# A change to a kernel

A Trainium2 kernel in raw Bass. Each change is traced through the code before it is run; then its result is given, and at the end why.

## The inputs

From the reference program:

~~~python
kernel_name = 'mk_recurrent_d1_jaxref_r4_ee35cf'
_drawn_inputs = setup_inputs
def setup_inputs(seed: int=0):
    np.random.seed(seed)
    _w = jnp.asarray
    def _L0_attn_setup():
        import jax, jax.numpy as jnp
        import numpy as np
        N_HEADS = 16
        ROPE_BASE = 10000.0
        def _rope(x):
            B, L, H, Dh = x.shape
            half = Dh // 2
            inv_freq = 1.0 / ROPE_BASE ** (jnp.arange(0, half, dtype=jnp.float32) / half)
            ang = jnp.arange(L, dtype=jnp.float32)[:, None] * inv_freq[None, :]
            cos = jnp.concatenate([jnp.cos(ang), jnp.cos(ang)], axis=-1).astype(x.dtype)
            sin = jnp.concatenate([jnp.sin(ang), jnp.sin(ang)], axis=-1).astype(x.dtype)
            cos = cos[None, :, None, :]
            sin = sin[None, :, None, :]
            x1, x2 = (x[..., :half], x[..., half:])
            rot = jnp.concatenate([-x2, x1], axis=-1)
            return x * cos + rot * sin
        key = jax.random.key(seed)
        k1, k2, k3 = jax.random.split(key, 3)
        B, L, D = (2, 512, 256)
        x = jax.random.normal(k1, (B, L, D), dtype=jnp.float32)
        w_qkv = jax.random.normal(k2, (3 * D, D), dtype=jnp.float32) * D ** (-0.5)
        w_out = jax.random.normal(k3, (D, D), dtype=jnp.float32) * D ** (-0.5)
        return {'x': x, 'w_qkv': w_qkv, 'w_out': w_out}
    _L0_attn_in = _L0_attn_setup()
    def _L0_ffn_setup():
        import jax, jax.numpy as jnp
        import numpy as np
        B, S, H, E, D = (4, 1024, 256, 8, 64)
        key = jax.random.key(seed)
        k0, k1, k2, k3, k4 = jax.random.split(key, 5)
        scale_h = 1.0 / np.sqrt(H)
        scale_d = 1.0 / np.sqrt(D)
        return {'x': jax.random.normal(k0, (B, S, H), dtype=jnp.float32), 'gate_w': jax.random.normal(k1, (E, H), dtype=jnp.float32) * scale_h, 'wg': jax.random.normal(k2, (E, H, D), dtype=jnp.float32) * scale_h, 'wu': jax.random.normal(k3, (E, H, D), dtype=jnp.float32) * scale_h, 'wd': jax.random.normal(k4, (E, D, H), dtype=jnp.float32) * scale_d}
    _L0_ffn_in = _L0_ffn_setup()
    _d = {'L0_attn_x': _L0_attn_in['x'], 'L0_attn_w_qkv': _L0_attn_in['w_qkv'], 'L0_attn_w_out': _L0_attn_in['w_out'], 'L0_ffn_gate_w': _L0_ffn_in['gate_w'], 'L0_ffn_wg': _L0_ffn_in['wg'], 'L0_ffn_wu': _L0_ffn_in['wu'], 'L0_ffn_wd': _L0_ffn_in['wd']}
    _x0 = _d['L0_attn_x']
    _d['L0_attn_x'] = jax.random.normal(jax.random.fold_in(jax.random.key(seed), 1), (2, 2048, 256), dtype=_x0.dtype)
    del _x0
    return _d
def setup_inputs(seed=0):
    import zlib
    import numpy as np
    out = dict(_drawn_inputs(seed))
    spreads = {}
    factors = {}
    for name, (base, spread) in spreads.items():
        noise = np.random.default_rng([zlib.crc32(name.encode()), seed]).standard_normal(out[name].shape)
        drawn = base * np.exp(spread * noise) if base else spread * noise
        out[name] = jnp.asarray(drawn.astype(out[name].dtype))
    for name, factor in factors.items():
        out[name] = (out[name] * factor).astype(out[name].dtype)
    return out
~~~

## The kernel

This version passes the check below. Parts that the changes do not touch are left out, as marked.

~~~python
import concourse.bass as bass
from concourse import mybir
from contextlib import ExitStack
def layer_kernel(nc, x_in, w_in, wout_in, wg_in, wu_in, wd_in, rope_in, ident_in, rank_in, out):
    F32, BF16, F32R = mybir.dt.float32, mybir.dt.bfloat16, mybir.dt.float32r
    ALU, ACT, AX = mybir.AluOpType, mybir.ActivationFunctionType, mybir.AxisListType
    B, L, D = 2, 2048, 256
    H, DH = 16, 16
    E, DE = 8, 64
    P = 128
    NT = B * L // P
    GT = 4
    NG = NT // GT
    W = GT * P
    KC = D // P
    KB = L // P
# ... lines 17 to 23 left out
    NF = NT + E - 1
# ... lines 25 to 27 left out
    def y_bank(i):
        return YB + i % 2 if i < NF - 1 else TBS[0]
# ... lines 30 to 32 left out
    FB = 3
    FP = 8
    NE = -(-NF // FP) * FP
    NF2 = -(-NF // 2)
    QK = 2 * D
    VG = D + E
    NPART = 2
    KR = 3 * DH
    KS = KR + NPART
    ABASE = 64
    HM = 2 * KC
    NM = NPART * HM
    NH = B * H
    QT = L // W
    SCALE = DH ** -0.5
    EPS = 1e-5
    NC = B * KC
    NR = 4
# ... lines 51 to 56 stand in the diff
    PVB = 3
    AB = 4
    AHEAD = KB + 6
    GROUPS = ((0, 1), (1, 2), (2, 4))
# ... lines 61 to 65 left out
    with ctx:
        def sb(name, shape, dt=F32):
            return ctx.enter_context(nc.sbuf_tensor(name, shape, dt))
        def sem(name):
            return ctx.enter_context(nc.semaphore(name))
        parts_d = nc.dram_tensor("parts_d", (NPART, 2, B * D, L), F32, kind="Internal").ap()
        onum_d = nc.dram_tensor("onum_d", (B * D, L), F32, kind="Internal").ap()
        orec_d = nc.dram_tensor("orec_d", (NH, L), F32, kind="Internal").ap()
        xs_d = nc.dram_tensor("xs_d", (NF * P, D), F32, kind="Internal").ap()
        ys_d = nc.dram_tensor("ys_d", (NF * P, D), F32, kind="Internal").ap()
        x_sb = sb("x_sb", [P, NT, D])
        v_sb = sb("v_sb", [P, NT, D])
        gate = sb("gate", [P, NT, D])
        turn = sb("turn", [P, NT, 2 * DH])
        ident = sb("ident", [P, P])
        before_b = sb("before_b", [P, P], BF16)
        ones_b = sb("ones_b", [P, P], BF16)
        rank = sb("rank", [P, E])
        sum_rows = sb("sum_rows", [P, P])
        mean = sb("mean", [P, NT])
        rstd = sb("rstd", [P, NT])
        shift_x = sb("shift_x", [P, NT])
# ... lines 88 to 95 stand in the diff
            for s in shape:
                n *= s
            words = n * (2 if dt == BF16 else 4) // 4
            flat = arena[:, at[0]:at[0] + words]
            at[0] += words
            assert at[0] <= ARENA
            if dt == BF16:
                flat = flat.bitcast(BF16)
            if len(shape) == 1:
                return flat
            names = "abcd"[:len(shape)]
            return flat.rearrange(f"p ({' '.join(names)}) -> p {' '.join(names)}", **dict(zip(names, shape)))
        w_sb = cut([KC, QK + VG])
        xnT = [cut([KC, W]) for _ in range(2)]
# ... lines 110 to 117 left out
        at[0] = 0
# ... lines 119 to 122 left out
        at[0] = 0
        wgu = cut([KC, E, 2 * DE])
        wd2 = cut([E, D])
        xs = [cut([FG, D]) for _ in range(XR)]
        xsT = [cut([KC, P]) for _ in range(XB)]
        inter = [cut([P]) for _ in range(2)]
        interT = [cut([P]) for _ in range(2)]
        ysb = [cut([FG, D]) for _ in range(XR)]
        assert at[0] <= HEADS_AT
        at[0] = HEADS_AT
        most = [cut([KB, len(GROUPS)]) for _ in range(2)]
        most_early = most[0].rearrange("p t c -> p (t c)")[:, 0:2 * KB].rearrange("p (t u) -> p t u", u=2)
        best_m = cut([KB])
# ... lines 136 to 142 stand in the diff
        hu = [turn[:, 20 + 2 * i:22 + 2 * i, :].rearrange("p t w -> p (t w)") for i in range(2)]
        prob = [cut([L]) for _ in range(2)]
        prob += [x_sb[:, i * KB // 2:(i + 1) * KB // 2, :].rearrange("p t d -> p (t d)") for i in range(2)]
        pst = [prob[i].rearrange("p (m t) -> p m t", m=NM) for i in range(2)]
        after_prob, at[0] = at[0], res_at
        res = [cut([2, D]) for _ in range(NR)]
        assert at[0] <= after_prob
        at[0] = after_prob
        vst = [cut([KB, 32]) for _ in range(2)]
        osb = [cut([W]) for _ in range(2)]
        zeros_at = at[0]
        zeros = cut([ZR, D])
        after_zeros, at[0] = at[0], zeros_at
# ... lines 156 to 163 left out
        at[0] = after_zeros
# ... lines 165 to 167 left out
        counts = cut([2 * E])
        tile_no = cut([NE])
        places = cut([FP])
        pos = cut([NT]).bitcast(mybir.dt.int32)
# ... lines 172 to 177 stand in the diff
        x_loaded = [sem(f"x_loaded{i}") for i in range(len(XCUT) - 1)]
        ident_loaded = sem("ident_loaded")
        first_loaded = sem("first_loaded")
        weights_loaded = sem("weights_loaded")
# ... lines 182 to 197 left out
        wo_loaded = sem("wo_loaded")
# ... lines 199 to 216 left out
        inter_ready = sem("inter_ready")
        inter_turned = sem("inter_turned")
        inter_out = sem("inter_out")
        down_staged = sem("down_staged")
# ... lines 221 to 223 left out
        gate_ready = sem("gate_ready")
# ... lines 225 to 228 left out
        a_loaded = [sem(f"a_loaded{i}") for i in range(2)]
        half_loaded = sem("half_loaded")
        e_scored = sem("e_scored")
        e_reduced = sem("e_reduced")
        a_scored = [sem(f"a_scored{i}") for i in range(len(GROUPS))]
# ... lines 234 to 239 stand in the diff
        loaded = [sem(f"loaded{i}") for i in range(2)]
        scored = [sem(f"scored{i}") for i in range(8)]
        exp_done = [sem(f"exp_done{i}") for i in range(8)]
# ... lines 243 to 275 left out
        from_one = [*pv_done, *exp_done, *o_out, *o_stored, *a_reduced, *spread_in, *rec_stored]
        counters_set = sem("counters_set")
        def past(n):
            return n + 1
# ... lines 280 to 282 left out
        def last_head(pi, s):
            return isinstance(pi, int) and pi == NP - 1 and s == 1
        def prob_of(pi, s, kb):
            return prob[kb % (2 if last_head(pi, s) else len(prob))]
        def b_bank(pi, s, kb, c):
            return LAST_BANKS[kb * QT + c] if last_head(pi, s) else BANKS[place_in_pair(s, kb, c)]
        def b_before(pi, s, kb, c):
            bank = b_bank(pi, s, kb, c)
            if last_head(pi, s):
                pairs, now = (NP - 1) * BANKS.count(bank), BANKS[:KB * QT] + LAST_BANKS[:kb * QT + c]
# ... lines 293 to 298 stand in the diff
            for i, (q_part, k_part) in enumerate(((0, 0), (0, 1), (1, 0))):
                at = base + i * DH
                eng.dma_start(qstack[at:at + DH, cols], parts_d[q_part, 0, rows, cols]).then_inc(done, 16)
                eng.dma_start(kstack[at:at + DH, cols], parts_d[k_part, 1, rows, cols]).then_inc(done, 16)
        @block.sync
        def _(sp):
            for i, (lo, hi) in enumerate(zip(XCUT, XCUT[1:])):
                sp.dma_start(x_sb[:, lo:hi, :], x_v[:, lo:hi, :]).then_inc(x_loaded[i], 16)
# ... lines 307 to 311 left out
            for p in range(NT // 2):
                b, t = divmod(p, KB // 2)
                sp.wait_ge(pt_out, 2 * p + 2)
                for m in range(NPART * 2):
                    a, qk = divmod(m, 2)
                    sp.dma_start(parts_d[a, qk, b * D:(b + 1) * D, t * 2 * P:(t + 1) * 2 * P].rearrange(
                        "(c p) t -> p c t", p=P),
                        pst[p % 2][:, m * KC:(m + 1) * KC, :]).then_inc(parts_stored[p % 2], 16)
                for i in range(2 * p, min(2 * p + 2, NF // ZR)):
                    clear_rows(i)
                if p == NT // 8 - 1:
# ... lines 323 to 325 left out
                    for base in (ABASE, 0):
                        stack_loads(sp, 0, qs[0], ks[0], base, half_loaded, slice(0, L // 2))
                if p == NT // 4 - 1:
                    for i in range(2):
                        sp.wait_ge(parts_stored[i], PSTORES * NT // 8)
                    stack_loads(sp, 0, qs[0], ks[0], ABASE, a_loaded[0], slice(L // 2, L))
                    stack_loads(sp, 0, qs[0], ks[0], 0, loaded[0], slice(L // 2, L))
# ... lines 333 to 348 left out
            def store_sums(head, s, pi):
                sp.wait_ge(o_out[s], past(pi + 1))
                sp.wait_ge(rec_stored[s], past(pi * 16))
# ... lines 352 to 364 left out
            def load_head(head, s):
                rows, m = slice(P - 2 * DH, P - DH), NC - 1
                sp.wait_ge(o_stored[s], past(16 * QT * NP))
                sp.dma_start(onum[rows, m, :], onum_d[head * DH:(head + 1) * DH, :]).then_inc(chunk_loaded, 16)
                sp.wait_ge(rec_stored[s], past(16 * NP))
                src = orec_d[head:head + 1, :].unsqueeze(1).to_broadcast([1, DH, L])
                sp.dma_start(orec[rows, :], src).then_inc(chunk_loaded, 16)
            def load_chunk(m, p0, p1):
                rows = slice(p0 * 2 * DH, p1 * 2 * DH)
# ... lines 374 to 376 left out
                for s in range(2):
                    sp.wait_ge(o_stored[s], past(16 * QT * (m * CP + p1)))
                sp.dma_start(onum[rows, m, :], onum_d[m * P + rows.start:m * P + rows.stop, :]).then_inc(chunk_loaded, 16)
                for s in range(2):
                    sp.wait_ge(rec_stored[s], past(16 * (m * CP + p1)))
                src = orec_d[heads, :].unsqueeze(1).to_broadcast([(p1 - p0) * 2, DH, L])
                sp.dma_start(orec[rows, :], src).then_inc(chunk_loaded, 16)
# ... lines 384 to 397 left out
            def load_experts():
# ... lines 399 to 403 left out
                for half in range(2):
                    for i in range(2):
                        rows = wd2[half * DE:(half + 1) * DE, :, :].rearrange("p (c i) d -> p c i d", i=2)
                        sp.dma_start(rows[:, :, i, :], wd_in[i * DE:(i + 1) * DE, :, :]).then_inc(expert_weights, 16)
# ... lines 408 to 415 left out
            def pair(pi, between=None):
                for s in range(2):
                    n = pi * 2 + s
                    known = isinstance(n, int)
                    if not known or n + 1 < NH:
                        shift(n + 1, 1 - s)
                    if not known or n + 3 < NH:
                        sp.wait_ge(a_scored[-1], n * KB + KB)
# ... lines 424 to 430 left out
                    if known and n == NH - 2:
                        for i in range(2):
                            sp.wait_ge(pv_done[i], past((NH - 1) * NB2))
# ... lines 434 to 440 left out
            for pi in range(FB - 1):
# ... lines 442 to 446 left out
            pair(FB - 1, experts)
            for m in range(NC):
                peeled = 2 * (m == NC - 1)
                with sp.Fori(max(m * CP, FB), (m + 1) * CP - peeled) as pi:
                    pair(pi)
# ... lines 452 to 457 stand in the diff
            load_chunk(NC - 1, 0, CP - 1)
            pair(NP - 1)
            for n in range(1, B * ENDT, 2):
                sp.wait_ge(res_ready[n % NR], n // NR + 1)
                sp.dma_start(out_v[:, 2 * n:2 * n + 2, :], res[n % NR]).then_inc(res_stored[n % NR], 16)
        @block.scalar
        def _(act):
            act.dma_start(ident[:], ident_in).then_inc(ident_loaded, 16)
# ... lines 466 to 472 stand in the diff
                nc.scalar.activation(tmp[:, 3, ts], tmp[:, 2, ts], ACT.Sqrt).then_inc(std_ready, 1)
            def normal(t):
                if t % GT == 0:
                    act.wait_ge(norm_ready, max(k for k in range(len(XCUT) - 1) if XCUT[k] <= t) + 1)
                ins = nc.scalar.activation(gate[:, t, :], x_sb[:, t, :], ACT.Identity, bias=shift_x[:, t:t + 1],
                                           scale=rstd[:, t:t + 1])
                if t % GT == GT - 1:
                    ins.then_inc(xn_ready, 1)
# ... lines 481 to 484 left out
            def xt_copy(n, i):
# ... lines 486 to 488 left out
                nc.scalar.copy(xnT[n % 2][:, :, i * 2 * P:(i + 1) * 2 * P],
                               ps[:, 4, :].rearrange("p (k t) -> p k t", k=KC)).then_inc(xt_out, 1)
            def qkv_copy(t):
# ... lines 492 to 495 left out
                nc.scalar.copy(qk_s[t % GT], ps[:, o, :])
                nc.scalar.copy(v_sb[:, t:t + 1, :], ps[:, o + 1, 0:D].unsqueeze(1))
                nc.scalar.copy(logits[:, t, :], ps[:, o + 1, D:VG]).then_inc(qkv_out, 1)
            def high_part(t):
# ... lines 500 to 503 left out
                nc.scalar.copy(pst[p % 2][:, 0:HM, half * P:(half + 1) * P].bitcast(F32R),
                               ps[:, 5, :].rearrange("p (m t) -> p m t", m=HM)).then_inc(hi_out, 1)
# ... lines 506 to 529 left out
            def sums_out(s, pi):
                act.wait_ge(pv_done[1], past(pi * KB + (s + 1) * NB2))
                act.wait_ge(spread_in[s], past(pi * 16))
                act.wait_ge(o_stored[s], past(pi * (16 * QT)))
                nc.scalar.copy(osb[s], ps[:, PVB, :]).then_inc(o_out[s], 1)
            def turned_out(i):
# ... lines 536 to 538 left out
                nc.scalar.copy(xsT[i % XB], ps[:, TBS[i % 2], 0:D].rearrange("p (k t) -> p k t", k=KC)).then_inc(xs_out, 1)
            def experts():
# ... lines 541 to 543 left out
                sums_out(1, FB - 1)
                for j in range(NF2 + 3):
                    for i in (2 * j - 6, 2 * j - 5):
                        if 0 <= i < NF:
# ... lines 548 to 551 left out
                            nc.scalar.activation(ysb[g % XR][:, z, :], ps[:, y_bank(i), 0:D], ACT.Silu).then_inc(y_out, 1)
                    for i in (2 * j, 2 * j + 1):
                        if i + 2 < NF:
                            turned_out(i + 2)
                        if i < NF:
                            act.wait_ge(hid_done, i + 1)
                            if i >= 2:
                                act.wait_ge(inter_ready, i - 1)
                            nc.scalar.activation(hr[i % 2], ps[:, EB + i % 2, 0:DE], ACT.Relu).then_inc(relu_done, 1)
                nc.scalar.activation(table_in[:, 1:2], table_in[:, 0:1], ACT.Exp)
            def exps(pi, s, first):
                for kb in range(KB):
                    slots = 2 if last_head(pi, s) and kb >= 2 else len(prob)
                    if not (isinstance(pi, int) and pi * 2 * KB + s * KB + kb < slots):
                        act.wait_ge(pv_done[kb % 2], past(pi * KB + (s * NB2 + kb // 2 + 1 - slots // 2)))
                    for c in range(QT):
                        bank = b_bank(pi, s, kb, c)
# ... lines 569 to 574 stand in the diff
                        if kb == 1 and c == (2 if last_head(pi, s) else 1) and not first:
                            sums_out(1 - s, pi - 1 + s)
            exps(0, 0, True)
            exps(0, 1, False)
            for pi in range(1, FB):
# ... lines 580 to 582 left out
            exps(FB, 0, True)
            exps(FB, 1, False)
            with act.Fori(FB + 1, NP - 1) as pi:
# ... lines 586 to 596 left out
        def _(dve):
            base, count = [0], [0]
            def link(ins, wait=True):
                count[0] += 1
                ins.then_inc(dve_step, 1)
                if wait:
                    dve.wait_ge(dve_step, base[0] + count[0])
            def statistics(lo, hi):
                for t in range(lo, hi):
                    nc.vector.bn_stats(stats[:, t, :], x_sb[:, t, :]).then_inc(stats_done, 1)
            def moments(k):
                ts = slice(XCUT[k], XCUT[k + 1])
# ... lines 609 to 615 left out
                nc.vector.scalar_tensor_tensor(out=tmp[:, 2, ts], in0=tmp[:, 0, ts], scalar=0.25, in1=tmp[:, 1, ts],
                                               op0=ALU.mult, op1=ALU.add).then_inc(var_ready, 1)
            def inverse(k):
# ... lines 619 to 621 left out
                nc.vector.scalar_tensor_tensor(out=shift_x[:, ts], in0=mean[:, ts], scalar=-1.0, in1=rstd[:, ts],
                                               op0=ALU.mult, op1=ALU.mult).then_inc(norm_ready, 1)
            dve.wait_ge(counters_set, 1)
            nc.vector.memset(table_in[:, 0:1], 0.0).then_inc(table_set, 1)
            for k in range(2):
# ... lines 627 to 630 left out
                if k == 0:
                    for j in range(GT):
                        ins = nc.vector.tensor_scalar(gate[:, j, :], x_sb[:, j, :], mean[:, j:j + 1], rstd[:, j:j + 1],
                                                      ALU.subtract, ALU.mult)
                    ins.then_inc(xn_ready, 1)
# ... lines 636 to 641 left out
            def rotate(t):
# ... lines 643 to 647 left out
                nc.vector.tensor_tensor(rab[t % 2].rearrange("p (h w d) -> p h w d", w=2, d=DH),
                                        qk_s[t % GT].rearrange("p (h o d) -> p h o d", o=1, d=DH).to_broadcast(full),
                                        turn[:, t:t + 1, :].rearrange("p o (w d) -> p o w d", w=2).to_broadcast(full),
                                        ALU.mult).then_inc(rotated, 1)
# ... lines 652 to 658 left out
            def reduce_early(n, t, u):
                dve.wait_ge(e_scored, n + 1)
                nc.vector.tensor_reduce(most_early[:, t, u:u + 1], ps[:, 6:8, :], AX.XY, ALU.max).then_inc(e_reduced, 1)
# ... lines 662 to 691 left out
            def reduce(t, head_slot, tile, u):
                lo, hi = GROUPS[u]
                dve.wait_ge(a_scored[u], t + (1 - KB))
                if hi - lo == 1:
                    nc.vector.tensor_reduce(most[head_slot][:, tile, u:u + 1], ps[:, AB + lo, :], AX.X,
                                            ALU.max).then_inc(a_reduced[u], 1)
                else:
                    nc.vector.tensor_reduce(most[head_slot][:, tile, u:u + 1], ps[:, AB + lo:AB + hi, :], AX.XY,
                                            ALU.max).then_inc(a_reduced[u], 1)
            def cut_maxima(k, head, head_slot, slot_before=None, uses=None):
                if k == 0:
                    if isinstance(head, int) and head == 0:
                        dve.wait_ge(e_reduced, NU)
                    else:
                        for u in range(len(GROUPS)):
                            dve.wait_ge(a_reduced[u], past(head * KB))
# ... lines 708 to 721 left out
            def route(ins):
                routed[0] += 1
                ins.then_inc(route_step, 1)
                dve.wait_ge(route_step, routed[0])
            def choose():
                full = [P, NT, E]
                dve.wait_ge(rows_zeroed, 16 * (NF // ZR))
# ... lines 729 to 732 left out
                nc.vector.tensor_tensor(won, hit, best_l.unsqueeze(2).to_broadcast(full), ALU.is_equal).then_inc(won_ready, 1)
            def experts_of_tiles(k):
                end = ends[(E.bit_length() - 1) % 2][:, E:2 * E - 1]
                by_8 = expert_f.rearrange("p (g z) -> p g z", z=FP)
                if k == 0:
                    dve.wait_ge(off_ready, 1)
                    route(nc.vector.tensor_tensor(past_end, tile_no.unsqueeze(2).to_broadcast([P, NE, E - 1]),
                                                  end.unsqueeze(1).to_broadcast([P, NE, E - 1]), ALU.is_ge))
                elif k == 1:
                    route(nc.vector.tensor_reduce(expert_f, past_end, AX.X, ALU.add))
                elif k == 2:
                    route(nc.vector.tensor_tensor(by_8, by_8, places.unsqueeze(1).to_broadcast([P, NE // FP, FP]), ALU.mult))
                elif k == 3:
                    route(nc.vector.tensor_reduce(packed_f, by_8, AX.X, ALU.add))
                elif k == 4:
# ... lines 748 to 751 left out
            for t in range(KB, AHEAD):
# ... lines 753 to 757 left out
            def invert(s, n):
                dve.wait_ge(spread_in[s], past(n * 16))
                nc.vector.reciprocal(spread[s], spread[s]).then_inc(rec_ready[s], 1)
            def step(pi, last_pair, s, kb):
                g = pi * (2 * KB) + (s * KB + kb)
                ahead = kb + AHEAD - KB
                coming = not (last_pair and s == 1)
                if kb == 1 and isinstance(pi, int) and pi < FB and pi + s:
                    experts_of_tiles(pi * 2 + s - 1)
# ... lines 767 to 773 stand in the diff
                        if isinstance(pi, int) and pi < FB:
                            if 0 <= k < CUTS:
                                cut_maxima(k, pi * 2 + (s + 1), 1 - s, s, (pi + 1) * 64)
                        elif k == 0:
                            for v in range(len(GROUPS)):
                                dve.wait_ge(a_reduced[v], past((pi * 2 + (s + 1)) * KB))
                            nc.vector.tensor_reduce(best_m, most[1 - s], AX.X, ALU.max).then_inc(best_ready, 1)
                        elif k == 2:
                            dve.wait_ge(low_ready, pi * 2 + (s + 1 - 2 * FB))
                            dve.wait_ge(shift_loaded[s], (pi + 1) * 64)
                            nc.vector.transpose(mrow, mpart).then_inc(mrow_ready, 1)
            def pair(pi, last_pair):
                for s in range(2):
                    for kb in range(KB):
                        step(pi, last_pair, s, kb)
            def experts():
                for j in range(NF2 + 1):
                    for i in (2 * j, 2 * j + 1):
                        if i >= NF:
                            continue
                        dve.wait_ge(relu_done, i + 1)
                        nc.vector.tensor_tensor(hu[i % 2], hr[i % 2], ps[:, EB + i % 2, DE:2 * DE], ALU.mult).then_inc(hu_ready, 1)
# ... lines 796 to 798 left out
                        nc.vector.tensor_tensor(inter[j % 2][:, i % 2 * DE:(i % 2 + 1) * DE], hu[i % 2], hr[i % 2],
                                                ALU.mult).then_inc(inter_ready, 1)
                    if j >= 1:
# ... lines 802 to 804 left out
                        nc.vector.tensor_copy(interT[(j - 1) % 2], ps[:, PVB, 0:P]).then_inc(inter_out, 1)
            for pi in range(FB):
# ... lines 807 to 817 left out
            link(nc.vector.reciprocal(prob[1][:, 0:W], ps[:, AB, :]))
            dve.wait_ge(o_out[1], past(NP))
            nc.vector.tensor_tensor(osb[1], osb[1], prob[1][:, 0:W], ALU.mult).then_inc(last_weighed, 1)
            for b in range(B):
                for i in range(ENDT):
                    n = b * ENDT + i
                    if n == 0:
                        dve.wait_ge(gate_ready, 16 * NT)
# ... lines 826 to 829 left out
                    link(nc.vector.tensor_tensor(res[n % NR], ps[:, n % 4, :].rearrange("p (t d) -> p t d", d=D),
                                                 gate[:, 2 * n:2 * n + 2, :], ALU.mult))
                    nc.vector.tensor_tensor(res[n % NR], res[n % NR], x_sb[:, 2 * n:2 * n + 2, :],
                                            ALU.add).then_inc(res_ready[n % NR], 1)
        @block.gpsimd
        def _(pool):
            for counter in from_one:
                pool.sem_inc(counter, 1)
            pool.sem_inc(counters_set, 1)
            def step(ins):
                done[0] += 1
                ins.then_inc(pool_step, 1)
                pool.wait_ge(pool_step, done[0])
            done = [0]
            TT = nc.gpsimd.tensor_tensor
            nc.gpsimd.memset(zeros, 0.0).then_inc(pads_zeroed, 1)
            step(nc.gpsimd.memset(ones_b[:], 1.0))
            step(nc.gpsimd.affine_select(before_b[:], ones_b[:], [[1, P]], ALU.is_gt, 0.0, base=0, channel_multiplier=-1))
            nc.gpsimd.iota(tile_no, [[1, NE]], base=0, channel_multiplier=0, allow_small_or_imprecise_dtypes=True)
# ... lines 849 to 854 stand in the diff
                ins = nc.gpsimd.memset(vst[s], 1.0)
            ins.then_inc(consts_ready, 1)
            pool.wait_ge(consts_ready, 1)
            pool.wait_ge(weights_loaded, 16 * NW)
            hd = DH // 2
            for lo, src in ((0, 0), (hd, 0), (2 * hd, hd), (3 * hd, 2 * hd)):
                nc.gpsimd.tensor_copy(turn[:, :, lo:lo + hd], rope[:, :, src:src + hd]).then_inc(turn_ready, 1)
            pool.wait_ge(ident_loaded, 16)
            nc.gpsimd.tensor_copy(sum_rows[:].rearrange("p (c i) -> p c i", i=32),
                                  ident[:, 0:P:32].unsqueeze(2).to_broadcast([P, QT, 32])).then_inc(sum_rows_ready, 1)
            pool.wait_ge(turn_ready, 4)
            pool.wait_ge(sum_rows_ready, 1)
            for i in range(2):
                for lo in (32, ABASE + 32):
                    nc.gpsimd.memset(ks[i][lo:lo + 32, :], -1.0).then_inc(first_ones, 1)
            pool.wait_ge(first_ones, 4)
            def add_turned(t):
# ... lines 872 to 876 left out
                for a in range(2):
                    TT(out[:, :, a, :], turned[:, :, 0, a, :], turned[:, :, 1, 1 - a, :], ALU.add).then_inc(rope_done, 1)
# ... lines 879 to 893 left out
            def assign():
# ... lines 895 to 899 left out
                step(nc.gpsimd.tensor_scalar(off, off, -2.0 ** 23, None, ALU.add))
                step(nc.gpsimd.tensor_copy(ends[0][:, E:], off))
                i, d = 0, 1
                while d < E:
                    step(TT(ends[1 - i][:, E:], ends[i][:, E:], ends[i][:, E - d:2 * E - d], ALU.add))
                    i, d = 1 - i, 2 * d
                step(TT(off, ends[i][:, E:], off, ALU.subtract))
                step(nc.gpsimd.tensor_scalar(off, off, float(P), -1.0, ALU.mult, ALU.add))
                TT(off, off, counts[:, 0:E], ALU.add).then_inc(off_ready, 1)
            def place(so_far):
# ... lines 910 to 912 left out
                step(TT(hit, so_far[:, KB:, :], off.unsqueeze(1).to_broadcast(full), ALU.add))
                step(TT(hit, hit, won, ALU.mult))
                for n in (4, 2):
                    step(TT(hit[:, :, 0:n], hit[:, :, 0:n], hit[:, :, n:2 * n], ALU.add))
                step(TT(pos_f.unsqueeze(2), hit[:, :, 0:1], hit[:, :, 1:2], ALU.add))
                step(nc.gpsimd.tensor_copy(pos, pos_f))
                pool.wait_ge(rows_zeroed, 16 * (NF // ZR))
                pool.wait_ge(xn_ready, NG)
            def scatter(lo, hi):
                for t in range(lo, hi):
# ... lines 923 to 926 left out
            def collect(lo, hi):
                if lo == 0:
                    for i in range(XR):
                        pool.wait_ge(y_stored[i], 16 * len(range(i, NF // FG, XR)))
                    pool.wait_ge(rows_sorted, 16 * NT)
                for t in range(lo, hi):
                    if t:
                        pool.wait_ge(gate_ready, 16 * t)
                    nc.gpsimd.indirect_dma_start(gate[:, t, :], None, ys_d,
                                                 bass.IndirectOffsetOnAxis(ap=pos[:, t:t + 1], axis=0)).then_inc(gate_ready, 16)
            def stage(b, j, s, pi):
                pool.wait_ge(o_out[s], past(pi))
                h = j * 2 + s
                pool.wait_ge(consts_ready, 1)
                nc.gpsimd.tensor_copy(vst[s][:, :, 1:1 + DH],
                                      v_sb[:, b * KB:(b + 1) * KB, bass.ds(h * DH, DH)]).then_inc(v_staged[s], 1)
            def stage_down():
                pool.wait_ge(expert_ready, 1)
                pool.wait_ge(expert_weights, 16 * 8)
                pool.wait_ge(v_staged[1], FB + 1)
                for i in range(1, NF, 2):
# ... lines 948 to 953 left out
                    if i > 1:
                        pool.wait_ge(down_staged, i // 2)
                    nc.gpsimd.tensor_copy(down_up[i // 2 % 2][DE:P, :].unsqueeze(1),
                                          wd2[DE:P, bass.ds(which, 1), :]).then_inc(down_staged, 1)
# ... lines 958 to 963 stand in the diff
                pool.wait_ge(mrow_ready, head)
                TT(mpart[:, 0:KB].bitcast(F32R), best_m, nothing, ALU.add).then_inc(high_ready, 1)
                pool.wait_ge(high_ready, n)
                TT(mpart[:, KB:2 * KB].bitcast(F32R), best_m, mpart[:, 0:KB], ALU.subtract).then_inc(low_ready, 1)
# ... lines 968 to 979 left out
            for pi in range(2, FB):
                for s in range(2):
                    stage(0, pi, s, pi)
            for s in range(2):
                stage(0, FB, s, FB)
            stage_down()
# ... lines 986 to 991 stand in the diff
            weigh(0)
            for m in range(2, NC):
# ... lines 994 to 999 stand in the diff
            cut_maxima(2 * NP - 1)
            pool.wait_ge(chunk_loaded, 16 * 2 * (NC + 1))
            nc.gpsimd.tensor_tensor(onum[0:P - DH, NC - 1, :], onum[0:P - DH, NC - 1, :], orec[0:P - DH, :],
                                    ALU.mult).then_inc(chunk_weighed, 1)
        @block.tensor
        def _(pe):
            pe.wait_ge(counters_set, 1)
            pe.wait_ge(ident_loaded, 16)
            for _ in range(WARM):
                nc.tensor.matmul(ps[:, 7, 0:P], ident[:], ident[:], start=True, stop=True)
            pe.wait_ge(first_loaded, 16)
            def turn_x(n, i):
# ... lines 1012 to 1014 left out
                for j in range(2 * i, 2 * i + 2):
                    for k in range(KC):
                        last = nc.tensor.transpose(ps[:, 4, (2 * k + j % 2) * P:(2 * k + j % 2 + 1) * P],
                                                   gate[:, n * GT + j, k * P:(k + 1) * P], ident[:])
                last.then_inc(xt_done, 1)
            def qkv(t, k):
# ... lines 1021 to 1027 left out
                nc.tensor.matmul(ps[:, o, :], xt, w_sb[:, k, 0:QK], start=(k == 0), stop=(k == KC - 1))
                last = nc.tensor.matmul(ps[:, o + 1, 0:VG], xt, w_sb[:, k, QK:QK + VG],
                                        start=(k == 0), stop=(k == KC - 1))
                if k == KC - 1:
# ... lines 1032 to 1039 left out
            def score_early(n, t, u):
                if n:
                    pe.wait_ge(e_reduced, n)
                else:
                    pe.wait_ge(half_loaded, 16 * 2 * LOADS)
                if n == HB:
                    pe.wait_ge(a_loaded[0], 16 * LOADS)
                    pe.wait_ge(loaded[0], 16 * LOADS)
                for h, base in enumerate((ABASE, 0)):
                    last = nc.tensor.matmul(ps[:, 6 + h, :], qs[0][base:base + KR, t * P:(t + 1) * P].bitcast(F32R),
                                            ks[0][base:base + KR, (2 * u + h) * W:(2 * u + h + 1) * W].bitcast(F32R),
                                            start=True, stop=True)
                last.then_inc(e_scored, 1)
            def spin(n, bank):
                for _ in range(n):
                    nc.tensor.matmul(ps[:, bank, 0:D], ident[:], x_sb[:, 0, :], start=True, stop=True)
# ... lines 1056 to 1076 left out
                early_score(t, 1)
            spin(SPIN, 0)
            for t in range(NT, NT + LAG):
                early_score(t, 0)
# ... lines 1081 to 1092 stand in the diff
                bank = b_bank(pi, s, kb, c)
                pe.wait_ge(exp_done[bank], past(b_before(pi, s, kb, c)))
                if last_head(pi, s) and kb * QT + c < QT:
                    pe.wait_ge(a_reduced[GROUP_OF[c]], past(NH * KB - KB))
                at = ABASE if last_head(pi, s) and c % 2 else 0
                nc.tensor.matmul(ps[:, bank, :], ks[s][at:at + KS, kb * P:(kb + 1) * P].bitcast(F32R),
                                 qs[s][at:at + KS, c * W:(c + 1) * W].bitcast(F32R), start=True, stop=True).then_inc(scored[bank], 1)
            def weigh_values(n, lo, hi):
                pi, in_pair = divmod(n, 2 * KB)
                s, kb = divmod(in_pair, KB)
                if kb == 0 and lo == 0:
                    pe.wait_ge(v_staged[s], pi + 1)
                    pe.wait_ge(o_out[1 - s], past(pi + s))
                if lo == 0:
                    for c in range(1, QT):
                        pe.wait_ge(exp_done[b_bank(pi, s, kb, c)], past(b_before(pi, s, kb, c) + 1))
                for c in range(QT):
                    last = nc.tensor.matmul(ps[32 * c:32 * (c + 1), PVB, lo:hi], vst[s][:, kb, :],
                                            prob_of(pi, s, kb)[:, c * W + lo:c * W + hi],
                                            start=(kb == 0 and lo == 0), stop=(kb == KB - 1 and hi == W))
                if hi == W:
                    last.then_inc(pv_done[kb % 2], 1)
            def weigh_behind(p, first):
# ... lines 1116 to 1118 left out
                if place == 0:
                    weigh_values(step, 0, W)
                elif place == 3:
                    weigh_values(step + 1, 0, W // 2)
                elif place == 5:
                    weigh_values(step + 1, W // 2, W)
            pe.wait_ge(pt_out, NT)
            pe.wait_ge(qkv_out, NT)
            pe.wait_ge(a_loaded[1], 16 * LOADS)
            pe.wait_ge(e_reduced, NU)
            for t in range(KB, AHEAD):
                if t == AHEAD - 1:
                    pe.wait_ge(loaded[0], 16 * LOADS)
# ... lines 1132 to 1142 left out
            nc.tensor.matmul(ps[:, PVB, 0:E], before_b[:], own_b, start=True, stop=True)
            nc.tensor.matmul(ps[:, PVB, E:2 * E], ones_b[:], own_b, start=True, stop=True).then_inc(counts_done, 1)
            pe.wait_ge(counts_out, 1)
            score(0, 0, 0, QT - 1)
            def pair(pi, last_pair, hold=False):
                for s in range(2):
                    for kb in range(KB):
                        held_back = hold and s == 1 and kb == KB - 1
                        g = pi * (2 * KB) + (s * KB + kb)
                        ahead = kb + AHEAD - KB
                        with_a = (not last_pair or (s == 0 and ahead < KB)) and not (pi == FB and s == 0 and kb == 0)
                        with_b = not (held_back or (last_pair and s == 1 and kb == KB - 1))
                        a_slot = (s + 1 + ahead // KB) % 2
                        b_slot, b_pi = (s, pi) if kb < KB - 1 else (1 - s, pi + s)
                        if with_a and ahead % KB == 0:
                            pe.wait_ge(a_loaded[a_slot], (pi + 2) * (16 * LOADS))
                        if with_b and kb == KB - 1:
                            pe.wait_ge(loaded[b_slot], (pi + 1 + s) * (16 * LOADS))
                            pe.wait_ge(shift_loaded[b_slot], (pi + 1 + s) * 64 + 64 * last_head(b_pi, b_slot))
                        first = FB * 2 * KB if pi >= FB else 0
# ... lines 1163 to 1165 left out
                            load_word(kb - 2)
                            if kb == 2:
                                expert_of(0)
                        for c in range(QT):
# ... lines 1170 to 1176 stand in the diff
                                if c == QT - 1:
                                    weigh_values(g - (s == 0), 0, W)
                            elif held_back:
                                if c == 0:
                                    weigh_values(g - 1, 0, W)
                                elif c == QT - 1:
                                    open_experts()
                                    weigh_values(g, 0, W)
                            else:
                                weigh_behind((g + 1) * QT + c, first)
            def turn_sorted(i):
# ... lines 1188 to 1192 left out
                for k in range(KC):
                    last = nc.tensor.transpose(ps[:, TBS[i % 2], k * P:(k + 1) * P], xs[g % XR][:, z, k * P:(k + 1) * P], ident[:])
# ... lines 1195 to 1201 left out
            def open_experts():
                for c in range(QT):
                    pe.wait_ge(exp_done[b_bank(FB - 1, 1, KB - 1, c)], past(b_before(FB - 1, 1, KB - 1, c) + 1))
                turn_sorted(0)
            def open_heads():
                pe.wait_ge(loaded[0], (FB + 1) * (16 * LOADS))
                pe.wait_ge(shift_loaded[0], (FB + 1) * 64)
                pe.wait_ge(xs_out, NF)
                pe.wait_ge(hu_ready, NF)
# ... lines 1211 to 1213 left out
            def experts():
                pe.wait_ge(a_reduced[GROUP_OF[TBS[1] - AB]], past(FB * 2 * KB + AHEAD - KB))
                turn_sorted(1)
                pe.wait_ge(expert_weights, 16 * 8)
                for j in range(NF2 + 2):
# ... lines 1219 to 1232 left out
                    if 1 <= j <= NF2:
                        if j == 1:
                            pe.wait_ge(o_out[1], past(FB))
                        pe.wait_ge(inter_ready, min(2 * j, NF))
                        if j >= 2:
                            pe.wait_ge(inter_out, j - 1)
                        nc.tensor.transpose(ps[:, PVB, 0:P], inter[(j - 1) % 2], ident[:]).then_inc(inter_turned, 1)
                    if j == NF2 + 1:
                        open_heads()
                    if j >= 2:
                        if j == 2:
                            pe.wait_ge(a_reduced[GROUP_OF[YB - AB]], past(FB * 2 * KB + AHEAD - KB))
# ... lines 1245 to 1247 left out
                        for i in (2 * j - 4, 2 * j - 3):
                            if i >= NF:
                                continue
                            if i % 2:
                                pe.wait_ge(down_staged, i // 2 + 1)
                                rows, weights = slice(DE, P), down_up[i // 2 % 2][DE:P, :]
                            else:
                                rows, weights = slice(0, DE), wd2[0:DE, bass.ds(which[i], 1), :]
# ... lines 1256 to 1258 left out
                pe.wait_ge(y_out, NF)
# ... lines 1260 to 1270 left out
            for b in range(B):
                for i in range(ENDT):
                    n = b * ENDT + i
                    if n == 0:
                        pe.wait_ge(wo_loaded, 16)
                    if i == 0:
                        pe.wait_ge(chunk_weighed, KC * (b + 1))
                    if b == B - 1 and i == 0:
                        pe.wait_ge(last_stored, 16 * QT)
                    if n == 1:
                        pe.wait_ge(o_out[1], past(NP))
                        pe.wait_ge(sum_rows_ready, 1)
                        pe.wait_ge(exp_done[AB], past(LAST_BANKS.count(AB)))
                        nc.tensor.matmul(ps[:, AB, :], sum_rows[:], osb[1], start=True, stop=True).then_inc(sums_spread, 1)
                    if n == PVB:
                        pe.wait_ge(o_out[1], past(NP))
# ... lines 1287 to 1294 left out
def kernel(L0_attn_x, L0_attn_w_qkv, L0_attn_w_out, L0_ffn_gate_w, L0_ffn_wg, L0_ffn_wu, L0_ffn_wd):
# ... lines 1296 to 1299 left out
    def rows(a):
# ... lines 1301 to 1327 left out
~~~

## The check

Each version is built for the chip and then run in the instruction-level simulator with its race detector on. The run must end, and the outputs must be finite and agree with the reference within bounds. A version can fail by a data race, a semaphore race, a deadlock, NaN or inf, wrong values, a read of memory that it has not written, or a refusal by the build. The simulator fills memory that was never written with NaN and refuses most reads of bytes that still belong to an earlier tile.

## Change 1, to the kernel above

~~~diff
--- before.py
+++ after.py
@@ -51,6 +51,9 @@
     CP = NH // 2 // NC
     LOADS = 6
     CUTS = 4
+    BY_DIFF = (5, 13)
+    LOWEST = -3.0e38
+    DIFF_TILES = slice(3, 12, 8)
     NBB = 3
     SPIN = 4
     WARM = 20
@@ -88,8 +91,9 @@
         table_in = sb("table_in", [P, 3])
         qs = [sb(f"qs{i}", [P, L]) for i in range(2)]
         ks = [sb(f"ks{i}", [P, L]) for i in range(2)]
-        ARENA = 18800
+        ARENA = 18320
         arena = sb("arena", [P, ARENA])
+        minus_q = [sb(f"minus_q{i}", [P, 2, P]) for i in range(2)]
         at = [0]
         def cut(shape, dt=F32):
             n = 1
@@ -136,7 +140,7 @@
         mpart = cut([NPART * KB])
         mrow = cut([NPART * KB])
         spread = [cut([L // P]) for _ in range(2)]
-        wo_sb = cut([KC, D])
+        wo_sb = turn[:, 16:32, :].rearrange("p (k t) w -> p k (t w)", k=KC)
         res_at = at[0]
         down_up = [turn[:, i * 8:(i + 1) * 8, :].rearrange("p t w -> p (t w)") for i in range(2)]
         hr = [turn[:, 16 + 2 * i:18 + 2 * i, :].rearrange("p t w -> p (t w)") for i in range(2)]
@@ -172,6 +176,8 @@
         expert = cut([NE // FP]).bitcast(mybir.dt.int32)
         packed_f = cut([NE // FP])
         nothing = cut([KB])
+        lowest = cut([2])
+        over = turn[:, 0:16, :].rearrange("p t w -> p (t w)")
         ps = ctx.enter_context(nc.psum_tensor("ps", [P, 8, 512], F32))
         def bank_b(i):
             return ps[:, i, :].bitcast(BF16)
@@ -234,6 +240,10 @@
         a_reduced = [sem(f"a_reduced{i}") for i in range(len(GROUPS))]
         mrow_ready = sem("mrow_ready")
         best_ready = sem("best_ready")
+        minus_ready = sem("minus_ready")
+        lowest_set = sem("lowest_set")
+        pool_free = sem("pool_free")
+        diff_ready = sem("diff_ready")
         high_ready = sem("high_ready")
         low_ready = sem("low_ready")
         shift_loaded = [sem(f"shift_loaded{i}") for i in range(2)]
@@ -293,6 +303,8 @@
             else:
                 pairs, now = pi * PAIR_BUSES[bank], BANKS[:place_in_pair(s, kb, c)]
             return pairs + now.count(bank)
+        def by_difference(pi, kb):
+            return kb in BY_DIFF and not (isinstance(pi, int) and pi < FB)
         block = ctx.enter_context(nc.Block())
         def stack_loads(eng, head, qstack, kstack, base, done, cols=slice(0, L)):
             rows = bass.ds(head * DH, DH)
@@ -452,6 +464,8 @@
                 if m == 0:
                     for i in range(XR):
                         sp.wait_ge(y_stored[i], 16 * len(range(i, NF // FG, XR)))
+                    sp.wait_ge(inter_ready, NF)
+                    sp.dma_start(wo_sb, wout_in).then_inc(wo_loaded, 16)
                 if not peeled:
                     load_chunk(m, 0, CP)
             pair(NP - 2)
@@ -466,7 +480,6 @@
             act.dma_start(w_sb, w_in).then_inc(first_loaded, 16)
             for dst, src in ((rope, rope_in), (rank[:], rank_in)):
                 act.dma_start(dst, src).then_inc(weights_loaded, 16)
-            act.dma_start(wo_sb, wout_in).then_inc(wo_loaded, 16)
             def root(k):
                 ts = slice(XCUT[k], XCUT[k + 1])
                 act.wait_ge(var_ready, k + 1)
@@ -569,6 +582,9 @@
                         act.wait_ge(scored[bank], b_before(pi, s, kb, c) + 1)
                         nc.scalar.activation(prob_of(pi, s, kb)[:, c * W:(c + 1) * W], ps[:, bank, :], ACT.Exp,
                                              scale=SCALE).then_inc(exp_done[bank], 1)
+                        if c == 0 and by_difference(pi, kb - 1) and not (last_head(pi, 1) and (s == 1 or kb - 1 + AHEAD >= 2 * KB)):
+                            act.wait_ge(a_scored[0], pi * (2 * KB) + (s * KB + kb - 1 + AHEAD + 1 - KB))
+                            nc.scalar.activation(over, ps[:, AB, :], ACT.Relu).then_inc(a_reduced[0], 1)
                         if isinstance(pi, int) and pi == 0 and s == 0 and kb == 0 and c == 2:
                             act.wait_ge(counts_done, 1)
                             nc.scalar.copy(counts, ps[:, PVB, 0:2 * E]).then_inc(counts_out, 1)
@@ -767,7 +783,16 @@
                 if kb == 5:
                     invert(1 - s, pi + s)
                 for u in range(len(GROUPS)):
-                    if not last_pair or (s == 0 and ahead < KB):
+                    if by_difference(pi, kb) and u < 2 and (not last_pair or (s == 0 and ahead < KB)):
+                        if u:
+                            t = g + AHEAD
+                            dve.wait_ge(a_scored[1], t + (1 - KB))
+                            dve.wait_ge(a_reduced[0], past(t + (1 - KB)))
+                            dve.sem_inc(diff_ready, 1)
+                            nc.vector.tensor_tensor_reduce(over, ps[:, AB + 1, :], over, 1.0, LOWEST, ALU.add, ALU.max,
+                                                           most[(s + 1 + ahead // KB) % 2][:, ahead % KB, 1:2]
+                                                           ).then_inc(a_reduced[1], 1)
+                    elif not last_pair or (s == 0 and ahead < KB):
                         reduce(g + AHEAD, (s + 1 + ahead // KB) % 2, ahead % KB, u)
                     k = 2 * (ahead - KB) + u // 2
                     if u != 1 and coming:
@@ -849,6 +874,7 @@
             for z in range(FP):
                 nc.gpsimd.memset(places[:, z:z + 1], float(E ** z))
             nc.gpsimd.memset(nothing, 0.0)
+            nc.gpsimd.memset(lowest, LOWEST)
             for i in range(2):
                 nc.gpsimd.memset(held[i][:, 0:KB, :], 0.0)
             for s in range(2):
@@ -958,6 +984,17 @@
             def weigh(m):
                 pool.wait_ge(chunk_loaded, 16 * 2 * (m + 1))
                 nc.gpsimd.tensor_tensor(onum[:, m, :], onum[:, m, :], orec, ALU.mult).then_inc(chunk_weighed, 1)
+            def negate(j, s, tiles):
+                pool.wait_ge(down_staged, NF // 2)
+                pool.wait_ge(a_loaded[s], j * (16 * LOADS) + 16 * LOADS)
+                TT(most[s][:, tiles, 0:1], lowest[:, 0:1].unsqueeze(1).to_broadcast([P, len(range(KB)[tiles]), 1]),
+                   nothing[:, 0:1].unsqueeze(1).to_broadcast([P, len(range(KB)[tiles]), 1]), ALU.add).then_inc(lowest_set, 1)
+                pool.wait_ge(lowest_set, 2 * j + (s - 2 * FB))
+                pool.sem_inc(pool_free, 1)
+                rows = qs[s][ABASE:ABASE + KR, :].rearrange("p (t i) -> p t i", i=P)
+                nc.gpsimd.tensor_scalar(minus_q[s][ABASE:ABASE + KR, :, :].bitcast(F32R), rows[:, DIFF_TILES, :], -1.0, None,
+                                        ALU.mult).then_inc(minus_ready, 1)
+                pool.wait_ge(minus_ready, 2 * j + (s - 2 * FB))
             def cut_maxima(head):
                 n = head - 2 * FB
                 pool.wait_ge(best_ready, n)
@@ -986,6 +1023,9 @@
             for j in range(FB, 2 * CP - 1):
                 for s in range(2):
                     n = 2 * (j - FB) + s
+                    if n == 0:
+                        negate(FB, 1, slice(11, 12))
+                    negate(j + 1, s, DIFF_TILES)
                     collect(NT * n // (2 * (2 * CP - 1 - FB)), NT * (n + 1) // (2 * (2 * CP - 1 - FB)))
                     cut_maxima(2 * j + s + 1)
                     stage(0, j + 1, s, j + 1)
@@ -994,6 +1034,7 @@
                 b, first = divmod(m * CP, H // 2)
                 with pool.Fori(first, first + CP) as j:
                     for s in range(2):
+                        negate(j + b * (H // 2), s, DIFF_TILES)
                         cut_maxima((j + b * (H // 2)) * 2 + (s - 1))
                         stage(b, j, s, j + b * (H // 2))
                 weigh(m - 1)
@@ -1081,12 +1122,17 @@
                 turn_q(t - LAG)
                 early_score(t, 1)
                 spin(SPIN, 0)
-            def score_a(t, head_slot, tile, c):
+            def score_a(t, head_slot, tile, c, minus=None):
                 u = GROUP_OF[c]
                 if c == GROUPS[u][0]:
                     pe.wait_ge(a_reduced[u], past(t - KB))
+                less = minus is not None and c == 0
                 ins = nc.tensor.matmul(ps[:, AB + c, :], qs[head_slot][ABASE:ABASE + KR, tile * P:(tile + 1) * P].bitcast(F32R),
-                                       ks[head_slot][ABASE:ABASE + KR, c * W:(c + 1) * W].bitcast(F32R), start=True, stop=True)
+                                       ks[head_slot][ABASE:ABASE + KR, c * W:(c + 1) * W].bitcast(F32R), start=True, stop=not less)
+                if less:
+                    pe.wait_ge(minus_ready, minus)
+                    ins = nc.tensor.matmul(ps[:, AB, :], minus_q[head_slot][ABASE:ABASE + KR, tile // 8, :].bitcast(F32R),
+                                           ks[head_slot][ABASE:ABASE + KR, W:2 * W].bitcast(F32R), start=False, stop=True)
                 if c == GROUPS[u][1] - 1:
                     ins.then_inc(a_scored[u], 1)
             def score(pi, s, kb, c):
@@ -1170,7 +1216,8 @@
                             if with_b:
                                 score(b_pi, b_slot, (kb + 1) % KB, c)
                             if with_a:
-                                score_a(g + AHEAD, a_slot, ahead % KB, c)
+                                score_a(g + AHEAD, a_slot, ahead % KB, c,
+                                        pi * 2 + (s + 1 + ahead // KB - 2 * FB) if by_difference(pi, kb) else None)
                             if last_head(b_pi, b_slot) or last_head(pi, s):
                                 if s == 1 and kb == 0 and c == QT - 2:
                                     weigh_values(g - 1, 0, W)
~~~

### Trace

1. Hunks in order.
- Constants `BY_DIFF`, `LOWEST`, `DIFF_TILES`.
- ARENA 18800→18320; new `minus_q` (2 × [P,2,P]).
- `wo_sb` moves from the arena to `turn[:,16:32]`.
- `lowest` is cut, and `over` = `turn[:,0:16]`.
- Four new semaphores; `by_difference`.
- SP loads `wo_sb` after the m=0 loop; the early ACT load is removed.
- ACT writes Relu of bank AB into `over`, incrementing `a_reduced[0]`.
- DVE skips u=0 and replaces u=1 with `tensor_tensor_reduce`.
- Pool gets the `lowest` memset, `negate` and its calls.
- PE adds an accumulating matmul in AB for c=0.

2. Space. Words per partition: x_sb, v_sb, gate 24576; turn 1024; ident, sum_rows 256; before_b and ones_b 128; rank 8; mean, rstd, shift_x 96; table_in 3; qs, ks 8192; arena 18320; minus_q 512. That is 53115 words, 212460 bytes, against about 212,800. Small padding fits in the roughly 350 bytes left. The arena loses 512 words (wo) and gains 2 (lowest), so use falls by 510 and the limit by 480. It fits. Some early-phase cuts are left out; the head region already held a weight from the start, so the shift alone shows no new overlap.

3. Arithmetic. AB receives q·k0, start=True stop=False, then −q·k1 with start=False: same bank, same columns, so has_written makes the second add. Relu gives max(k0−k1,0); adding bank AB+1 (q·k1) gives max(k0,k1). It goes to column 1 of `most`; column 0 must hold LOWEST. For kb=5, ahead=11, tile 11, tile//8=1; for kb=13, ahead=19, tile 3, index 0. `DIFF_TILES` is 3 and 11 in that order. Shapes match: [48,2,128] both sides, partitions 64–111. `ks[W:2W]` is the c=1 block. The reduce has one PSUM input and one SBUF input, which is legal. Pool touches only SBUF.

4. Are the counts of `minus_ready` right? Pool runs heads 2FB+1, 2FB+2, …; waits are 2j+s−2FB: (FB,1)→1, (FB+1,0)→2, (FB+1,1)→3. The list loop ends at j+1=2CP−1=7; the Fori parts run 8–11 and 12–15, so the last head is 31. PE at pi=FB, s=0: kb=5 asks 1, kb=13 asks 2. For the last pair s=0 kb=5 the head is 31, count 25, met by negate(15,1). Tile 3 of head 2FB+1 is scored at pi=FB−1, by the ordinary reduce, hence `slice(11, 12)`. Consistent.

5. Does ACT fire exactly where DVE skips? ACT at kb=6 and 14 tests kb−1 = 5 and 13, waiting for g+AHEAD+1−KB, as DVE does. On the last pair, DVE takes the branch only for s=0, ahead<16: kb=5 only. ACT excludes s=1 and kb−1+22≥32: 5 gives 27, kept; 13 gives 35, excluded. Equal sets. Both use pi≥FB.

6. Can two engines incrementing `a_reduced[0]` confuse a wait? ACT's increment for t follows `a_scored[0]` for t, which PE issued after `a_reduced[0] >= past(t-KB)`, so every earlier increment has landed. DVE's increment for t+1 needs a score PE holds until ACT's. The increments are serial.

7. `over`. RAW: DVE waits `a_reduced[0] past(t+(1-KB))`, ACT's increment. WAR: the next Relu, eight tiles later, waits an `a_scored[0]` that PE reaches only after waiting `a_reduced[1]` for the earlier tile, incremented by the reading instruction. Against `down_up` in the same bytes: Pool wrote it before `negate`, which waits `down_staged` = 19 = NF//2; PE read it in `experts` ahead of these scores, and PE completes matmuls in program order, as the Trainium skill states. Ordered.

8. `most` column 0. Could Pool overwrite head H−2's values while DVE still reduces them? In both loops `negate` of H follows `cut_maxima(H-2)` on Pool, whose `best_ready` wait is on that reduction. For the first two, H=2FB+1 and H=2FB+2, heads 2FB−1 and 2FB were cut in DVE's pair FB−1, before DVE's `experts`; Pool has passed `stage_down`, whose slot reuse (waits left out) follows those. The visible part, PE's down matmuls needing `inter_ready`, supports this; the deciding wait line itself is left out. LOWEST reaches DVE through `lowest_set`, minus_ready, PE, a_scored.

9. `minus_q` and `qs`. Rewriting for H waits `a_loaded[s]` for H, and SP loads that only after `a_scored[-1]` covers all of head H−2, so PE's reads are finished. The DMA into `qs[s]` for the next head likewise follows a_scored, which follows minus_ready, so Pool's read is done. `lowest` and `nothing` are written before the `consts_ready` instruction, and each Q7 core reads only its own partitions.

10. Deadlock? negate(H) needs load H, made at SP n=H−3 after `shift(H-2)`, and cut(H−2) precedes negate(H) on Pool. At the chunk boundary, `load_chunk(0)` needs sums of head 2CP−1, hence B of head 2CP at kb=1; shift(2CP) is issued at n=2CP−1 from cut(2CP), in Pool step (CP−1,1), whose negate needs only the load at n=2CP−2. No cycle. ACT's wait at kb=6 c=0 comes after that exp; PE scores B(6,0), then A c=0, needing only a_reduced[0] and minus_ready. DVE then proceeds. Pool's `stage` finishes around kb=1 of the next head, before kb=13 needs the next negation.

11. `wo_sb` over turn 16–31 replaces hr and hu (16–23). SP waits `inter_ready` NF, the last instruction reading hr and hu. PE still waits `wo_loaded` 16, and only one DMA increments it. `rotate`'s reads of turn precede on DVE. `over` ends at tile 16, disjoint.

12. `pool_free` and `diff_ready` have no waiter, so neither can be met wrongly. `a_scored[0]` is still incremented once, now on the second matmul, so no reader meets bank AB mid-group.

13. Weighing: no fault is found. The riskiest access is Pool's LOWEST write into `most`, closed by `pool.wait_ge(best_ready, n)` one head earlier; the second is `over`, closed by PE's a_reduced[1] wait. What remains is the builder's acceptance of the new reduce and the arena lines left out. The forecast is a pass.

Verdict before the run: it passes the check (chance of passing: 77 in 100).

### Result

The version failed with a data race.

~~~text
RaceCondition: Serialization hazard (Pool instruction with Q7 core 4 reading SBUF partitions 64-79 then Pool instruction with Q7 core 0 reading SBUF partitions 64-79): the earlier instruction completes at semaphore $154 >= 64 and engine Pool has only waited for $154 >= 48 when the current instruction issues; two Q7 cores both reading, or both writing, the same 16 SBUF partitions at the same time can corrupt data and hang the Pool engine (seen on trn2 hardware). Make the Pool engine wait for the earlier instruction's completion before it issues the current one.
Earlier instruction:
I-6425 :  PL DMACopy out=[dt.float32@gate_set+768:[[8192, 128], [1, 256]]] in=[dt.float32@ys_d_set:[[256, 4992], [1, 256]], dt.int32@arena_set+18199:[[18320, 128], [1, 1]], R[Pool_last_index_6423]] queue=qPoolDynamic mode=Copy oob_is_err=True cce_op=AluOpType.bypass single_packet=False ant_dge_precooked=False  update:S[gate_ready]+=16
Current instruction:
I-6439 :  PL TensorScalarPtr out=[dt.float32r@minus_q1_set+16384:[[256, 48], [1, 256]]] in=[dt.float32@qs1_set+131456:[[2048, 48], [1024, 2], [1, 128]], -1] op0=AluOpType.mult reverse0=False op1=AluOpType.bypass reverse1=False apply_transpose=False is_tensor_scalar_addr=False is_scalar_tensor_tensor=False is_tensor_tensor_scan=False negate_second_output=False  update:S[minus_ready]++1
~~~

## Trying a fix

The message pairs two Pool instructions: the gather into `gate` at offset 768, which is tile 3, and the `tensor_scalar` of `negate` into `minus_q1`. `collect(0, 4)` runs at n = 0 and waits `16 * t` only before each gather, so its last wait is 48, while tile 3 lands at 64. At n = 1 `negate(FB + 2, 1, DIFF_TILES)` comes next, and its waits on `down_staged`, `a_loaded`, `lowest_set` say nothing of that DMA. The gather reads its offsets in `pos` with core 4 on partitions 64-79; the new operand starts at `ABASE` = 64, so core 0 reads those partitions. The added `negate` set this off. A repair must wait for the last gather of every batch before the next shifted read. The end of `collect` serves all eight batches, the last of which precedes the Fori calls.

~~~diff
--- before.py
+++ after.py
@@ -961,4 +961,5 @@
                     nc.gpsimd.indirect_dma_start(gate[:, t, :], None, ys_d,
                                                  bass.IndirectOffsetOnAxis(ap=pos[:, t:t + 1], axis=0)).then_inc(gate_ready, 16)
+                pool.wait_ge(gate_ready, 16 * hi)
             def stage(b, j, s, pi):
                 pool.wait_ge(o_out[s], past(pi))
~~~

Each batch now ends at `gate_ready` 16 * hi: 64 after the first, 512 after the last. No later increment can come before its wait, and a gather depends on nothing that Pool has yet to issue, so no cycle arises. Space does not change. The remaining risk is a fault hidden behind this one: an unwaited `stage` copy before the shifted read, though the `lowest_set` wait follows it on every core, or the new reduce. A pass is likelier. Chance of passing: 77 in 100.

The patched version passed the check.

The run confirms that the missing gather wait was the only fault this check found; it was not run on a chip. The patch cures it. It gives up the overlap of each batch's last gather with `cut_maxima` and `stage`, which start at partition 0. One name in the try is false: "`negate(FB + 2, 1, DIFF_TILES)`" should be `negate(FB + 1, 1, DIFF_TILES)`, since j = FB = 3. No other printed place needs mending.

## Why change 1 failed

The deciding rule is stated by the message: two Q7 cores may not both read the same 16 partitions unless Pool has waited for the earlier instruction. Cores are counted from the operand's start partition. The passing kernel has the same `collect`, but its printed Pool work beside it (`mpart`, `best_m`, `vst`) starts at 0, with the core map of `pos`; shifted starts came earlier.

The hazard is real on trn2. Whether this pair overlaps on a chip is unclear: the `lowest_set` wait requires all eight cores to finish a later instruction, but it does not count the gather's own completion.

The trace in hindsight. Step 9 stopped short: "each Q7 core reads only its own partitions". The clause holds for `lowest` and `nothing`, which start at partition 0, but not as a rule for `negate`: the operand of its `tensor_scalar` starts at `ABASE = 64`, and step 9 never worked out that core map. Reads of different tensors seemed harmless, so the Pool neighbours of the new `tensor_scalar` were never listed.

No step visited `collect` as a neighbour, although the call order `negate`, `collect`, `cut_maxima`, `stage`, then the next `negate` is printed. `negate` itself waits on `lowest_set` before, and on `minus_ready` after, its partition-64 instruction, a printed sign that shifted starts need completion waits.

Step 13 therefore ranked the wrong access as riskiest, and its forecast of a pass was false. The recounts in steps 2 (53115 words) and 4 (counts 1 to 25) hold, and the patched version passed with both unchanged.

To carry over. When a change adds a Pool instruction, or puts one beside new neighbours, work out which Q7 core serves each group of 16 partitions, counting from each operand's start. List the earlier Pool instructions that touch the same partitions from another core, indirect DMA offset reads included, and find what makes Pool wait for each one's completion before the later one issues, the last trip of a loop above all.
